# A change to a kernel

A Trainium2 kernel in raw Bass. Each change is traced through the code before it is run; then its result is given, and at the end why.

## The inputs

From the reference program:

~~~python
kernel_name = 'mk_prb_d2_jaxref_r8_ae8c75'
~~~

The reference program's inputs, by name, type and shape:

~~~text
L0_attn_x: float32 [1, 1024, 256]
L0_attn_W_K: float32 [16, 128, 256]
L0_attn_W_Q: float32 [16, 128, 256]
L0_attn_W_V: float32 [16, 128, 256]
L0_attn_W_O: float32 [256, 2048]
L0_ffn_w_fc: float32 [1024, 256]
L0_ffn_w_proj: float32 [256, 1024]
L1_attn_qkv_w: float32 [768, 256]
L1_attn_qkv_norm_w: float32 [256]
L1_attn_proj_w: float32 [256, 256]
L1_attn_proj_norm_w: float32 [256]
L1_attn_norm_w: float32 [256]
L1_attn_s: float32 [16]
L1_ffn_gate_weight: float32 [32, 256]
L1_ffn_gate_up_proj: float32 [32, 192, 256]
L1_ffn_down_proj: float32 [32, 256, 96]
L1_ffn_merge_groups: int32 [32]
L1_ffn_dominant_experts: int32 [8]
~~~

## The kernel

This version passes the check below. Parts that the changes do not touch are left out, as marked.

~~~python
from contextlib import ExitStack
import numpy as np
import concourse.bass as bass
from concourse import mybir
F32 = mybir.dt.float32
F32R = mybir.dt.float32r
BF16 = mybir.dt.bfloat16
I32 = mybir.dt.int32
ALU = mybir.AluOpType
ACT = mybir.ActivationFunctionType
AX = mybir.AxisListType
P = 128
class Order:
    def __init__(self, names, act, dve, banks):
        self.names, self.at, self.act, self.dve, a, d = names, {}, {}, {}, 0, 0
        self.bank = {name: n % banks if isinstance(banks, int) else banks[n] for n, name in enumerate(names)}
        self.last = {b: name for name, b in self.bank.items()}
        self.before = {}
        for n, name in enumerate(names):
            same = [x for x in names[:n] if self.bank[x] == self.bank[name]]
            self.before[name] = same[-1] if same else None
            a += any(name.startswith(x) for x in act)
# ... lines 23 to 28 left out
    def __init__(self, order, banks, g, a, d):
        self.order, self.banks, self.g, self.a, self.d = order, banks, g, a, d
    def bank(self, name):
        return self.banks[self.order.bank[name]]
    def ready(self, name):
        return self.g + self.order.at[name] + 1
    def acted(self, name):
        return self.a + self.order.act[name]
    def read(self, name):
        return self.d + self.order.dve[name]
class Memory:
    def __init__(self, nc, first, last):
        self.nc, self.next, self.last = nc, first, last
    def take(self, name, shape, dt=F32):
        size = 1
        for n in shape[1:]:
            size *= n
        size = (size * (2 if dt == BF16 else 4) + 31) // 32 * 32
        at, self.next = self.next, self.next + size
        assert self.next <= self.last, (name, self.next, self.last)
        return self.nc.alloc_sbuf_tensor_at(name, shape, dt, offset=at)
def transformer_kernel(nc, x, w_k, w_q, w_v, w_o, w_fc, w_proj, qkv_w, qkv_norm_w, proj_w, proj_norm_w, norm_w, decay,
                       gate_w, gate_up, down, merge, dominant, out, dbg=None):
    _, TOK, D = x.shape
    H, DH, _ = w_q.shape
    NT, KT = TOK // P, D // P
    PAIRS = H // 2
    F = w_fc.shape[0]
    FT_ = F // P
    CH = 512
    NCH = TOK // CH
    SCALE = float(DH) ** -0.5
    EPS_LN, EPS_BIT, EPS_F32, EPS_OUT = 1e-5, 1e-6, float(np.finfo(np.float32).eps), 1e-6
    QB = 128.0
    H1, D1 = decay.shape[0], D // decay.shape[0]
    E, I2, _ = gate_up.shape
    I = I2 // 2
    G = dominant.shape[0]
    HALF = H1 // 2
    ctx = ExitStack()
    with ctx:
        def sem(name):
            return ctx.enter_context(nc.semaphore(name))
# ... lines 72 to 88 left out
        ngamma = always.take("ngamma", [P, 4])
# ... lines 90 to 145 left out
        q1T = m.take("q1T", [P, 2, TOK])
        qdT = m.take("qdT", [P, 2, TOK])
        k1T = [m.take(f"k1T{n}", [P, 2, TOK]) for n in "eo"]
        causal = m.take("causal", [P, 4, 4, P])
        masked = m.take("masked", [P, 4, 4, P])
        dist = m.take("dist", [P, P])
# ... lines 152 to 154 left out
        negs_rows = m.take("negs_rows", [P, H1])
        kdecay = m.take("kdecay", [P, H1])
        normw = m.take("normw", [P, D])
        small = m.take("small", [P, 16])
        o1 = m.take("o1", [P, NT, D])
        state = m.take("state", [P, 2, P])
        state_new = m.take("state_new", [P, 2, P])
        kd = m.take("kd", [P, D])
        v1 = m.take("v1", [P, D])
        st_n = [m.take(f"st_n{n}", [P, KT, P], F32R) for n in "hl"]
        st_k = [m.take(f"st_k{n}", [P, 2, P]) for n in "eo"]
        st_q = m.take("st_q", [P, 2, P])
        st_qd = m.take("st_qd", [P, 2, P])
        graw = m.take("graw", [E, D])
        gT = [m.take(f"gT{n}", [P, KT, E], F32R) for n in "hl"]
        lg = m.take("lg", [P, NT, E])
        pb = m.take("pb", [P, NT, E])
        sel = m.take("sel", [P, NT, 2, E])
# ... lines 173 to 189 left out
        xn_dram = nc.dram_tensor("xn_scratch", [P, NT, D], F32)
        raw1_dram = nc.dram_tensor("raw1_scratch", [P, 8, D], F32)
        tern_dram = nc.dram_tensor("tern_scratch", [P, 8, D], BF16)
        sc = [ctx.enter_context(nc.psum_tensor(f"sc{n}", [P, 2, CH], F32)) for n in range(2)]
        tp = [ctx.enter_context(nc.psum_tensor(f"tp{n}", [P, CH], F32)) for n in range(2)]
        gp = [ctx.enter_context(nc.psum_tensor(f"gp{n}", [P, CH], F32)) for n in range(2)]
        S = {name: sem(name) for name in (
            "x_in x_in2 fc_in pr_in raws_in xq_step raw1_in tern1_done tern1_out tern1_step q_in kv_in o_in xq_in spill const_pool consts1 dve_step pool_step xn_done absum_done "
            "tern_done xq_done zero_done s_ready max_done exp_done rcp_done pn_done t_ready t_hi t_lo g_ready g_hi g_lo "
            "ffn_step ffn_pow l1_in sems_in tern_in gu_in dn_in r_ready r_act r_dve sums_done hq_done x2_done sel_done "
            "prep_done staged decays masks_done decay_in pb_done xvar_done pool_waits dve_waits state_done a_hi a_lo ma_done "
            "post_step y_done out_done").split()}
        (x_in, x_in2, fc_in, pr_in, raws_in, xq_step, raw1_in, tern1_done, tern1_out, tern1_step, q_in, kv_in, o_in, xq_in, spill, const_pool, consts1, dve_step, pool_step, xn_done,
         absum_done, tern_done, xq_done, zero_done, s_ready, max_done, exp_done, rcp_done, pn_done, t_ready, t_hi, t_lo,
         g_ready, g_hi, g_lo, ffn_step, ffn_pow, l1_in, sems_in, tern_in, gu_in, dn_in, r_ready, r_act, r_dve, sums_done,
         hq_done, x2_done, sel_done, prep_done, staged, decays, masks_done, decay_in, pb_done, xvar_done, pool_waits, dve_waits, state_done, a_hi,
         a_lo, ma_done, post_step, y_done, out_done) = S.values()
        XT = [f"XT{k * NCH + c}" for c in range(NCH) for k in range(KT)]
        QK = [f"{w}{a}{c}" for a in range(2) for w in "QK" for c in range(NCH)]
        V4 = [f"V{n}" for n in range(4)]
        T8 = [f"T{n}" for n in range(8)]
        ACT_READS = ("XT", "W", "Q", "K", "V", "AV", "FT", "F0", "F1", "H")
        DVE_READS = ("XT", "W", "Q", "K", "V", "AV", "FT", "H", "GM", "GN", "T", "O", "FP")
        START = Order(XT + ["Wq", "Wk", "GM", "Q00", "Q01", "Wv", "K00", "K01", "GN"] + T8, ACT_READS, DVE_READS, 2)
        BESIDE = {0: ["Q10"], 1: ["K10"], 2: ["V0"], 3: ["Q11"], 4: ["K11"], 5: ["V1"], 6: ["V2", "Wo"], 7: ["V3", ("AV01", 0, 2)],
                  8: [("AV01", 2, 4)], 9: [("AV01", 4, 6)], 10: [("AV01", 6, 8)], 11: [("AV00", 0, 2)], 12: [("AV00", 2, 4), "FT"],
                  13: ["Wq"], 14: ["Wk"], 15: ["Wv", ("AV11", 0, 2)]}
        WITH_TILES = ["Q10", "K10", "V0", "Q11", "K11", "V1", "V2", "Wo", "V3", "AV01", "AV00", "FT", "Wq", "Wk", "Wv", "AV11"]
        AFTER = ["F0", "F1", "K00", "Q00", "K01", "Q01", "O2", "AV10", "O3", "H0", "H1", "O0", "FP", "O1"]
        NAMES = WITH_TILES + AFTER
        BANKS = [n % 2 for n in range(len(WITH_TILES))] + [0, 2, 3, 1, 0, 2, 3, 1, 0, 2, 3, 1, 0, 2]
        NEXT_PAIR = ("Wq", "Wk", "Wv", "Q00", "K00", "Q01", "K01")
        here = [n for n, name in enumerate(NAMES) if name not in NEXT_PAIR]
        ROUND = Order(NAMES, ACT_READS, DVE_READS, BANKS)
        LAST = Order([NAMES[n] for n in here], ACT_READS, DVE_READS, [BANKS[n] for n in here])
        banks4 = [gp[0], gp[1], tp[0], tp[1]]
        start = Round(START, banks4, 0, 0, 0)
        def attention_round(u):
            return Round(LAST if isinstance(u, int) else ROUND, banks4, START.n + u * ROUND.n, START.na + u * ROUND.na,
                         START.nd + u * ROUND.nd)
        def reads_after(name):
            return min(o.nd - o.dve[name] for o in (START, ROUND) if name in o.at)
        def reads_after_bank(b):
            return min(o.nd - o.dve[o.last[b]] for o in (START, ROUND) if b in o.last)
        last_round = attention_round(PAIRS - 1)
        TILE = [NT - 1 - s % NT for s in range(2 * NT)]
        TG = [0]
        for i in TILE:
            TG.append(TG[-1] + (2 if i >= 4 else 1))
        NTG = TG[-1]
        LAG = 3
        FSTEPS = 11
        XSTEP = 2
        XSTEPS = 11
        L1_LOADS = 3 + 2 * KT + 2
        ACT1 = ("GT", "XA", "XB", "QA", "KA", "SL", "WG", "WD", "V", "GA", "OC", "OT")
        DVE1 = ("TQ", "TP", "GT", "XA", "LG", "XB", "QA", "KA", "SL", "WG", "WD", "KV", "UP", "WB", "SC", "ST", "OT", "PO")
        PRE1 = Order(["TQ0", "TQ1", "TQ2", "TP", "GT"] + [f"XA{c}" for c in range(4)] + ["LG"] + [f"XB{c}" for c in range(4)]
                     + [f"{n}{b}{c}" for n in ("QA", "KA") for b in range(2) for c in range(NCH)] + ["SL0", "SL1"], ACT1, DVE1, 4)
        ROUND1 = Order(["WG", "WD", "GA0", "UP0", "WB0", "KV", "V", "SC0", "SC1", "GA1", "UP1", "WB1", "SC2", "SC3",
                        "OC", "ST"], ACT1, DVE1, 4)
# ... lines 251 to 253 left out
        def round1(i):
            return Round(ROUND1, banks4, PRE1.n + i * ROUND1.n, PRE1.na + i * ROUND1.na, PRE1.nd + i * ROUND1.nd)
# ... lines 256 to 258 left out
        def widths(i):
            n = (i + 1) * P
            if n <= CH:
                return [(0, 0, max(n, 2 * P))]
            return [(0, 0, n // 2), (1, n // 2, n // 2)]
        def score_view(t, i):
            n = (i + 1) * P
            return t[:, 0, 0:n] if n <= CH else t[:, :, 0:n // 2]
        def prob_view(t, i):
            n = (i + 1) * P
            return t[:, 0:n] if n <= CH else t[:, 0:n].rearrange("p (b n) -> p b n", b=2)
        def chunk(t, c):
            return t[:, c * CH:(c + 1) * CH]
        def finished(s, r):
            names = [x_ if isinstance(x_, str) else x_[0] for x_ in BESIDE[s] if isinstance(x_, str) or x_[2] == 4 * (int(x_[0][3]) + 1)]
            return [x_ for x_ in names if x_ in r.order.at]
# ... lines 275 to 289 left out
            if name == "FT":
                return [t[:] for t in fxT]
            if name[0] == "H":
                c = int(name[1])
                return [t[:, 4 * c:4 * c + 4, :] for t in hT]
            raise KeyError(name)
        def as_shape(src, dst):
            n = 1
            for k in dst.shape[1:]:
                n *= k
            s = src[0:dst.shape[0], 0:n]
            return s if len(dst.shape) == 2 else s.rearrange("p (a b) -> p a b", b=dst.shape[2])
        @block.sync
        def _(sp):
            def load_kv(pair):
                for w, src in (("k", w_k), ("v", w_v)):
                    sp.dma_start(wraw[w][:], src[bass.ds(2 * pair, 2)].rearrange("a h d -> h a d")).then_inc(kv_in, 16)
            def load_q(pair):
                sp.dma_start(wraw["q"][:], w_q[bass.ds(2 * pair, 2)].rearrange("a h d -> h a d")).then_inc(q_in, 16)
            def load_o(pair):
                sp.dma_start(wraw["q"][:], w_o.rearrange("(m p) f -> p m f", p=P)[:, :, bass.ds(pair * 2 * DH, 2 * DH)])\
                  .then_inc(o_in, 16)
            def load_xq(t):
                sp.dma_start(xq_tile[:].rearrange("p (a d) -> p a d", a=1), xn_dram.ap()[:, bass.ds(t, 1), :]).then_inc(xq_in, 16)
            def load_raw1(t):
                sp.dma_start(raw1[:].rearrange("p (a d) -> p a d", a=1), raw1_dram.ap()[:, bass.ds(t, 1), :]).then_inc(raw1_in, 16)
            def store_tern1(t):
                sp.wait_ge(tern1_done, t + 1)
                sp.dma_start(tern_dram.ap()[:, bass.ds(t, 1), :], tern1_tile[:].rearrange("p (a d) -> p a d", a=1)).then_inc(tern1_out, 16)
            for c in range(NCH):
                tiles = slice(c * NT // NCH, (c + 1) * NT // NCH)
# ... lines 321 to 331 left out
            sp.wait_ge(xn_done, NT)
            sp.dma_start(xn_dram.ap(), xn[:]).then_inc(spill, 16)
            sp.wait_ge(raws_in, 32)
            sp.dma_start(raw1_dram.ap(), raw_l1[:]).then_inc(spill, 16)
            sp.wait_ge(spill, 32)
            load_xq(0)
            load_raw1(0)
            def prefetch(u, r, more):
                sp.wait_ge(g_ready, r.ready("Wo"))
                load_q(u + 1)
                sp.wait_ge(g_ready, r.ready("FT"))
                load_xq(u + 1)
                sp.wait_ge(g_ready, r.ready("Wq"))
                load_o(u + 1)
                if more:
                    sp.wait_ge(g_ready, r.ready("Wv"))
                    load_kv(u + 2)
                store_tern1(u)
                load_raw1(u + 1)
# ... lines 351 to 369 left out
            def load_expert(i):
                e = sp.value_load(dom[0:1, bass.ds(i, 1)], min_val=0, max_val=E - 1)
                sp.dma_start(raw_gu[:], gate_up[bass.ds(e, 1)].rearrange("a (m i) d -> (a i) m d", m=2)).then_inc(gu_in, 16)
                sp.dma_start(raw_dn[:], down[bass.ds(e, 1)].rearrange("a (m p) i -> (a p) m i", p=P)).then_inc(dn_in, 16)
# ... lines 374 to 383 left out
        def _(pool):
            n = [0]
            def link(ins):
                n[0] += 1
                ins.then_inc(pool_step, 1)
                pool.wait_ge(pool_step, n[0])
# ... lines 390 to 401 left out
            for c in range(NCH):
                tiles = slice(c * NT // NCH, (c + 1) * NT // NCH)
                pool.wait_ge(xvar_done, c + 1)
                nc.gpsimd.tensor_tensor(rstd[:, tiles], rstd[:, tiles], half[:, tiles], ALU.pow).then_inc(const_pool, 1)
            def normalise(u, s):
                pool.wait_ge(rcp_done, 2 * NT * u + s + 1)
                pool.sem_inc(pool_waits, 1)
                w = (TILE[s] + 1) * P
                nc.gpsimd.tensor_scalar(prob[s % 4][:, 0:w], prob[s % 4][:, 0:w], rinv[:, s % 4:s % 4 + 1], 1.0,
                                        ALU.mult, ALU.mult).then_inc(pn_done, 1)
            with pool.Fori(0, PAIRS) as u:
# ... lines 413 to 417 left out
                pool.wait_ge(raw1_in, 16 * (u + 1))
                nc.gpsimd.tensor_copy(thr_now[:], thr_l1[:, :, bass.ds(u, 1)]).then_inc(tern1_step, 1)
                pool.wait_ge(tern1_step, 3 * u + 1)
                pool.sem_inc(pool_waits, 1)
                nc.gpsimd.tensor_scalar(above1[:], raw1[:], thr_now[:, 0, 0:1], None, ALU.is_gt).then_inc(tern1_step, 1)
                nc.gpsimd.tensor_scalar(below1[:], raw1[:], thr_now[:, 1, 0:1], None, ALU.is_lt).then_inc(tern1_step, 1)
                pool.wait_ge(tern1_step, 3 * u + 3)
                pool.wait_ge(tern1_out, 16 * u)
                nc.gpsimd.tensor_tensor(tern1_tile[:], below1[:], above1[:], ALU.subtract).then_inc(tern1_done, 1)
                pool.wait_ge(ffn_step, FSTEPS * u + 4)
                nc.gpsimd.tensor_tensor(hrow[:, 0:1], hrow[:, 0:1], half[:, 0:1], ALU.pow).then_inc(ffn_pow, 1)
            pool.wait_ge(g_lo, last_round.read("O1"))
            link(nc.gpsimd.iota(dist[:], pattern=[[1, P]], base=0, channel_multiplier=-1, allow_small_or_imprecise_dtypes=True))
            link(nc.gpsimd.iota(small[:, 0:1], pattern=[[1, 1]], base=P, channel_multiplier=-1, allow_small_or_imprecise_dtypes=True))
            link(nc.gpsimd.iota(qdecay[:], pattern=[[0, 2], [1, P]], base=0, channel_multiplier=0, allow_small_or_imprecise_dtypes=True))
            link(nc.gpsimd.iota(iota_g[:], pattern=[[1, G]], base=0, channel_multiplier=0, allow_small_or_imprecise_dtypes=True))
            link(nc.gpsimd.memset(zero_b[:], 0.0))
            nc.gpsimd.memset(state[:], 0.0).then_inc(state_done, 2)
            link(nc.gpsimd.memset(blocks[:], 1.0))
            bv = blocks[:].rearrange("p (g d) -> p g d", d=D1)
            link(nc.gpsimd.affine_select(out=bv, in_=bv, compare_op=ALU.is_ge, fill=0.0, base=0,
                                         pattern=[[-D1, HALF], [0, D1]], channel_multiplier=1))
            link(nc.gpsimd.affine_select(out=bv, in_=bv, compare_op=ALU.is_ge, fill=0.0, base=D1 - 1,
                                         pattern=[[D1, HALF], [0, D1]], channel_multiplier=-1))
            nc.gpsimd.memset(top[:], 0.0).then_inc(consts1, 1)
            for k in range(2):
                pool.wait_ge(post_step, k + 1)
                nc.gpsimd.tensor_tensor(rows[:, k, :], rows[:, k, :], half[:], ALU.pow).then_inc(sums_done, 1)
            pool.wait_ge(masks_done, 1)
            cz = causal[:].rearrange("p a b t -> p (a b) t")
            nc.gpsimd.affine_select(out=cz, in_=cz, compare_op=ALU.is_ge, fill=0.0, base=0,
                                    pattern=[[0, H1], [1, P]], channel_multiplier=-1).then_inc(prep_done, 1)
            pool.wait_ge(r_dve, pre1.read("SL1"))
            pool.wait_ge(sel_done, 2)
            with pool.Fori(0, G) as i:
                r = round1(i)
                pool.wait_ge(r_ready, r.g)
                tok = bass.ds(i * P, P)
                for n_ in range(2):
                    nc.gpsimd.tensor_copy(st_n[n_][:], nT[n_][:, :, tok].bitcast(F32)).then_inc(staged, 1)
                for n_ in range(2):
                    nc.gpsimd.tensor_copy(st_k[n_][:], k1T[n_][:, :, tok]).then_inc(staged, 1)
                nc.gpsimd.tensor_copy(st_q[:], q1T[:, :, tok]).then_inc(staged, 1)
                nc.gpsimd.tensor_copy(st_qd[:], qdT[:, :, tok]).then_inc(staged, 1)
                nc.gpsimd.tensor_copy(st_hot[:].rearrange("e (a i) -> e a i", a=1), onehot[:, bass.ds(i, 1), :]).then_inc(staged, 1)
            for k in range(2):
                pool.wait_ge(y_done, k + 1)
                nc.gpsimd.tensor_tensor(rows[:, 2 + k, :], rows[:, 2 + k, :], half[:], ALU.pow).then_inc(sums_done, 1)
        @block.scalar
        def _(act):
            def high(names, r):
                for name in names:
                    act.wait_ge(g_ready, r.ready(name))
                    if name in ("F0", "F1"):
                        c = int(name[1])
                        nc.scalar.activation(chunk(h, c), r.bank(name)[:], ACT.Gelu, scale=ngamma[:, 0:1]).then_inc(g_hi, 1)
                        continue
                    dst = place(name, 0)[0]
                    nc.scalar.activation(dst, as_shape(r.bank(name), dst), ACT.Copy,
                                         scale=SCALE if name[0] == "Q" else 1.0).then_inc(g_hi, 1)
            def exp(u, s):
                act.wait_ge(max_done, 2 * NT * u + s + 1)
                if s >= 4:
                    act.wait_ge(t_ready, NTG * u + TG[s - 3])
                nc.scalar.activation(prob_view(prob[s % 4], TILE[s]), score_view(sc[s % 2], TILE[s]), ACT.Exp,
                                     bias=nmax[:, s % 4:s % 4 + 1], accum_out=rsum[:, s % 4:s % 4 + 1]).then_inc(exp_done, 1)
            def high_p(u, s):
                i = TILE[s]
                for b in range(TG[s + 1] - TG[s]):
                    w = min(4, i + 1 - 4 * b)
                    act.wait_ge(t_ready, NTG * u + TG[s] + b + 1)
                    q = (i % 4) * P
                    nc.scalar.activation(pT[i // 4][0][:, 4 * b:4 * b + w, q:q + P],
                                         tp[(TG[s] + b) % 2][:, 0:w * P].rearrange("p (j q) -> p j q", q=P),
                                         ACT.Copy).then_inc(t_hi, 1)
            def heads(u, r):
                for s in range(2 * NT):
                    if s >= 1:
                        high(finished(s - 1, r), r)
                    if s >= LAG:
                        high_p(u, s - LAG)
                    exp(u, s)
                high(finished(2 * NT - 1, r), r)
                for s in range(2 * NT - LAG, 2 * NT):
                    high_p(u, s)
                high(["AV11"], r)
            def magnitude(k, t):
                w = t.shape[1] * t.shape[2]
                if k:
                    act.wait_ge(absum_done, k)
                nc.scalar.activation(junk[:, 0:w].rearrange("p (a b) -> p a b", b=t.shape[2]), t, ACT.Abs,
                                     accum_out=absum[:, k:k + 1]).then_inc(absum_done, 1)
# ... lines 510 to 527 left out
            act.wait_ge(g_lo, last_round.read("O1"))
            act.wait_ge(l1_in, 16 * L1_LOADS)
            act.wait_ge(consts1, 1)
            act.wait_ge(decay_in, 1)
            for b in range(2):
                nc.scalar.activation(qdecay[:, b, :], qdecay[:, b, :], ACT.Exp, scale=colw[:, 6 + b:7 + b]).then_inc(decays, 1)
            nc.scalar.activation(kdecay[:], negs_rows[:], ACT.Exp, scale=small[:, 0:1]).then_inc(decays, 1)
            nc.scalar.activation(colw[:, 8:10], colw[:, 6:8], ACT.Exp, scale=float(P)).then_inc(decays, 1)
            for a in range(4):
                for b in range(2):
                    for c in range(2):
                        hh = HALF * b + 2 * a + c
                        last = nc.scalar.activation(causal[:, a, 2 * b + c, :], dist[:], ACT.Exp, scale=negs_rows[:, hh:hh + 1])
            last.then_inc(masks_done, 1)
            def high1(name, r):
                act.wait_ge(r_ready, r.ready(name))
                src = r.bank(name)
                if name == "GT":
                    d, scale = gT[0][:], 1.0
                elif name[:2] in ("XA", "XB"):
                    c = int(name[2])
                    k = c // NCH
                    d = (x2T if name[1] == "A" else nT)[0][:, k, (c % NCH) * CH:(c % NCH + 1) * CH]
                    scale = 1.0 if name[1] == "A" else colw[:, k:k + 1]
                elif name[:2] == "QA":
                    d, scale = q1T[:, int(name[2]), int(name[3]) * CH:(int(name[3]) + 1) * CH], ngamma[:, 2:3]
                elif name[:2] == "KA":
                    d, scale = k1T[0][:, int(name[2]), int(name[3]) * CH:(int(name[3]) + 1) * CH], colw[:, 12:13]
                elif name[:2] == "SL":
                    d, scale = chunk(selT, int(name[2])), 1.0
                elif name == "WG":
                    d, scale = guT[0][:].rearrange("p k m i -> p k (m i)"), 1.0
                elif name == "WD":
                    d, scale = dnT[0][:], 1.0
                else:
                    c = int(name[2])
                    k = c // NCH
                    d, scale = nT[0][:, k, (c % NCH) * CH:(c % NCH + 1) * CH], colw[:, 2 + k:3 + k]
                nc.scalar.activation(d, as_shape(src, d), ACT.Copy, scale=scale).then_inc(r_act, 1)
            for name in PRE1.names:
                if name == "LG":
                    continue
                if name[:2] == "QA" and name == "QA00":
                    act.wait_ge(sel_done, 1)
                    nc.scalar.activation(pb[:], lg[:], ACT.Exp).then_inc(pb_done, 1)
                if any(name.startswith(v) for v in ACT1):
                    high1(name, pre1)
            with act.Fori(0, G) as i:
                r = round1(i)
                high1("WG", r)
                high1("WD", r)
                for c in range(2):
                    name = f"GA{c}"
                    act.wait_ge(r_ready, r.ready(name))
                    act.wait_ge(r_dve, r.d - ROUND1.nd + ROUND1.dve[f"UP{c}"])
                    nc.scalar.activation(silu[:, c, :], r.bank(name)[0:I, :], ACT.Silu).then_inc(r_act, 1)
                    if c == 0:
                        act.wait_ge(r_ready, r.ready("V"))
                        nc.scalar.activation(v1[:], r.bank("V")[:, 0:D], ACT.Copy, scale=ngamma[:, 2:3]).then_inc(r_act, 1)
                    act.wait_ge(r_dve, r.read(f"WB{c}"))
                    act.wait_ge(ma_done, 2 * i + c + 1)
                    nc.scalar.activation(aT[0][:, c, :], actv[:, c, :], ACT.Copy).then_inc(a_hi, 1)
                act.wait_ge(r_ready, r.ready("OC"))
                nc.scalar.activation(o1[:, bass.ds(i, 1), :].rearrange("p a d -> p (a d)"), r.bank("OC")[:, 0:D], ACT.Copy, scale=float(D1) ** -0.5)\
                  .then_inc(r_act, 1)
            act.wait_ge(staged, 7 * G)
            for k in range(4):
                high1(f"OT{k}", post1)
        @block.vector
        def _(dve):
            n = [0]
            def link(ins, wait=True):
                n[0] += 1
                ins.then_inc(dve_step, 1)
                if wait:
                    dve.wait_ge(dve_step, n[0])
            def settle():
                dve.wait_ge(dve_step, n[0])
            def layer_stats(src, tiles=range(NT)):
                for t in tiles:
                    link(nc.vector.bn_stats(stats[:, t, :], src[:, t, :]), False)
                settle()
                for t in tiles:
                    link(nc.vector.bn_aggr(mv[:, t, :], stats[:, t, :]), False)
                settle()
            for c in range(NCH):
# ... lines 614 to 616 left out
                nc.vector.tensor_scalar(rstd[:, tiles[0]:tiles[-1] + 1], mv[:, tiles[0]:tiles[-1] + 1, 1], EPS_LN, None,
                                        ALU.add).then_inc(xvar_done, 1)
            for t in range(NT):
                if t % (NT // NCH) == 0:
# ... lines 621 to 623 left out
            def low(names, r):
                for name in names:
                    bank = r.bank(name)
                    if name[0] == "T":
                        c = int(name[1])
                        dve.wait_ge(g_ready, r.ready(name))
                        dst = fcT[:, :, 2 * c * P:2 * (c + 1) * P] if c < 4 else prT[:, 2 * (c - 4):2 * (c - 4) + 2, :]
                        nc.vector.tensor_copy(dst, bank[:].bitcast(BF16)[:, 0:CH].rearrange("p (a b) -> p a b", a=2)).then_inc(g_lo, 1)
                    elif name == "GM":
                        dve.wait_ge(g_ready, r.ready(name))
                        nc.vector.tensor_scalar(gamma[:, 0:2], bank[:, 0:2], 1.0 / (F * D), None, ALU.mult).then_inc(g_lo, 1)
                        dve.wait_ge(g_lo, r.read(name))
                        link(nc.vector.tensor_scalar(thr[:, 0:2], gamma[:, 0:2], EPS_BIT, 0.5, ALU.add, ALU.mult))
# ... lines 637 to 661 left out
            def tern(k, dst, src, w, sig):
                a = above[:, 0:w].rearrange("p (a b) -> p a b", b=src.shape[2])
                link(nc.vector.tensor_scalar(a, src, thr[:, k:k + 1], None, ALU.is_gt))
                ins = nc.vector.scalar_tensor_tensor(out=dst, in0=src, scalar=nthr[:, k:k + 1], in1=a, op0=ALU.is_lt,
                                                     op1=ALU.subtract)
                link(ins)
                if sig:
                    nc.vector.memset(hrow[:, 7:8], 0.0).then_inc(tern_done, 1)
# ... lines 670 to 676 left out
                def after(k):
                    dve.wait_ge(xq_step, XSTEPS * u + k)
# ... lines 679 to 708 left out
            def row_max(u, s):
                dve.wait_ge(s_ready, 2 * NT * u + s + 1)
                i = TILE[s]
                nc.vector.tensor_reduce(nmax[:, s % 4:s % 4 + 1], score_view(sc[s % 2], i), AX.X if i < 4 else AX.XY,
                                        ALU.max, negate=True).then_inc(max_done, 1)
            def recip(u, s):
                dve.wait_ge(exp_done, 2 * NT * u + s + 1)
                nc.vector.reciprocal(rinv[:, s % 4:s % 4 + 1], rsum[:, s % 4:s % 4 + 1]).then_inc(rcp_done, 1)
            def low_p(u, s):
                i = TILE[s]
                for b in range(TG[s + 1] - TG[s]):
                    w = min(4, i + 1 - 4 * b)
                    dve.wait_ge(t_hi, NTG * u + TG[s] + b + 1)
                    q = (i % 4) * P
                    nc.vector.tensor_tensor(pT[i // 4][1][:, 4 * b:4 * b + w, q:q + P],
                                            tp[(TG[s] + b) % 2][:, 0:w * P].rearrange("p (j q) -> p j q", q=P),
                                            pT[i // 4][0][:, 4 * b:4 * b + w, q:q + P].bitcast(F32),
                                            ALU.subtract).then_inc(t_lo, 1)
# ... lines 727 to 741 left out
                def did(ins, k):
                    ins.then_inc(ffn_step, 1)
                def after(k):
                    dve.wait_ge(ffn_step, FSTEPS * u + k)
# ... lines 746 to 770 left out
            def ffn_out(u, r):
                dve.wait_ge(g_ready, r.ready("FP"))
                dve.wait_ge(g_lo, r.read("FP") - 1)
                a = acc[:, bass.ds(u, 1), :].rearrange("p a d -> p (a d)")
                nc.vector.scalar_tensor_tensor(out=a, in0=r.bank("FP")[:, 0:D], scalar=ngamma[:, 1:2], in1=a, op0=ALU.mult,
                                               op1=ALU.add).then_inc(g_lo, 1)
                dve.wait_ge(g_lo, r.read("FP"))
# ... lines 778 to 821 left out
            def squares(src, junk_, k):
                for t in range(NT):
                    link(nc.vector.scalar_tensor_tensor(out=junk_[:, t, :], in0=src[:, t, :], scalar=1.0, in1=src[:, t, :],
                                                        op0=ALU.mult, op1=ALU.mult, accum_out=rows[:, k, t:t + 1]), False)
                settle()
# ... lines 827 to 840 left out
                def minus(hi, lo, scale=None):
                    s_ = as_shape(src, lo)
                    if scale is None:
                        return nc.vector.tensor_tensor(lo, s_, hi.bitcast(F32), ALU.subtract)
                    return nc.vector.scalar_tensor_tensor(out=lo, in0=s_, scalar=scale, in1=hi.bitcast(F32), op0=ALU.mult,
                                                          op1=ALU.subtract)
# ... lines 847 to 913 left out
                    def over_experts(v):
                        return v.rearrange("p (t a) -> p t a", a=1).to_broadcast([P, NT, E])
# ... lines 916 to 967 left out
        def _(pe):
            mm = nc.tensor.matmul
            def free(r, name):
                before = r.order.before[name]
                if before in r.order.read_by_dve:
                    pe.wait_ge(g_lo, r.read(before))
                elif before:
                    pe.wait_ge(g_hi, r.acted(before))
                elif r.order.bank[name] >= 2:
                    pe.wait_ge(t_lo, r.groups + NTG - (3 - r.order.bank[name]))
                elif r is not start:
                    pe.wait_ge(g_lo, r.d - reads_after_bank(r.order.bank[name]))
                return r.bank(name)
            def three(out, lhs, rhs, start, stop, **kw):
                mm(out, lhs[0], rhs[0], start=start, stop=False, **kw)
                mm(out, lhs[0], rhs[1], start=False, stop=False, **kw)
                return mm(out, lhs[1], rhs[0], start=False, stop=stop, **kw)
            def transposes(g, blocks_, idn, dt=None):
                for k, b in enumerate(blocks_):
                    last = nc.tensor.transpose(g[:, k * P:(k + 1) * P], b, idn)
                return last
            def w_transposes(w, r, pair):
                g = free(r, "W" + w)
                pe.wait_ge(*{"q": (q_in, 16 * (pair + 1)), "o": (o_in, 16 * (pair + 1))}.get(w, (kv_in, 32 * (pair + 1))))
                raw = wraw["q" if w == "o" else w]
                transposes(g, [raw[:, a, k * P:(k + 1) * P] for k in range(2) for a in range(2)], ident[:]).then_inc(g_ready, 1)
            def project(name, r):
                a, c = int(name[1]), int(name[2])
                g = free(r, name)
                w = wT[name[0].lower()]
                if name[1:] == "00":
                    pe.wait_ge(g_lo, r.read("W" + name[0].lower()))
                for k in range(KT):
                    last = three(g[:], [v[:, k, a * P:(a + 1) * P] for v in w],
                                 [v[:, k, c * CH:(c + 1) * CH] for v in xnT], k == 0, k == KT - 1)
                last.then_inc(g_ready, 1)
            def values(name, r):
                c = int(name[1])
                g = free(r, name)
                if name == "V0":
                    pe.wait_ge(g_lo, r.d - reads_after("Wv"))
                for t in range(2):
                    for k in range(KT):
                        last = three(g[:, t * 2 * P:(t + 1) * 2 * P], [v[:, k, (2 * c + t) * P:(2 * c + t + 1) * P] for v in xnT],
                                     [v[:, k, :] for v in wT["v"]], k == 0, k == KT - 1)
                last.then_inc(g_ready, 1)
# ... lines 1014 to 1030 left out
            def p_transposes(u, s, r):
                pe.wait_ge(pn_done, 2 * NT * u + s + 1)
                i = TILE[s]
                for b in range(TG[s + 1] - TG[s]):
                    k = TG[s] + b
                    if k >= 2:
                        pe.wait_ge(t_lo, NTG * u + k - 1)
                    else:
                        pe.wait_ge(g_lo, r.d - reads_after_bank(2 + k))
                    transposes(tp[k % 2], [prob[s % 4][:, j * P:(j + 1) * P] for j in range(4 * b, min(4 * b + 4, i + 1))],
                               ident[:]).then_inc(t_ready, 1)
            def attend(u, name, r, j0, j1):
                a, c = int(name[2]), int(name[3])
                J = 4 * (c + 1)
# ... lines 1045 to 1058 left out
            def outputs(name, r):
                c = int(name[1])
                g = free(r, name)
                if c in (0, NT // 4):
                    pe.wait_ge(g_lo, r.read("AV10" if c == 0 else "AV11"))
                for t in range(2):
                    for a in range(2):
                        q = (2 * c + t) * P
                        last = three(g[:, t * 2 * P:(t + 1) * 2 * P], [v[:, q:q + P] for v in zT[a]],
                                     [v[:, a, :] for v in wT["o"]], a == 0, a == 1)
                last.then_inc(g_ready, 1)
# ... lines 1070 to 1106 left out
            def heads(u, r):
                r.groups = NTG * u
                for s in range(2 * NT):
                    scores(u, s, r)
                    if s >= LAG:
                        p_transposes(u, s - LAG, r)
                    beside(u, r, s)
                for k in range(LAG):
                    p_transposes(u, 2 * NT - LAG + k, r)
                    attend(u, "AV11", r, 2 * k + 2, 2 * k + 4)
# ... lines 1117 to 1144 left out
            def after_heads(u, r):
                for name in AFTER:
                    if name not in r.order.at:
                        continue
                    if name[0] in "QK":
                        project(name, r)
                    elif name[0] == "A":
                        attend(u, name, r, 0, 4)
                    elif name[0] == "O":
                        outputs(name, r)
                    else:
                        ffn(name, u, r)
# ... lines 1157 to 1163 left out
            def free1(r, name):
                at, o, g, a, d = r.order.at[name], r.order, r.g, r.a, r.d
                if o.before[name]:
                    before = o.before[name]
                elif r is pre1:
                    return r.bank(name)
                else:
                    o = ROUND1
                    before = o.names[o.n - 4 + at]
                    a, d = a - o.na, d - o.nd
                if before in o.read_by_dve:
                    pe.wait_ge(r_dve, d + o.dve[before])
                else:
                    pe.wait_ge(r_act, a + o.act[before])
                return r.bank(name)
# ... lines 1179 to 1196 left out
            def token_transposes(name, src, done, base, r):
                c = int(name[2])
                g = free1(r, name)
                k, c = c // NCH, c % NCH
                pe.wait_ge(done, base + 4 * c + 4)
                transposes(g, [src[:, 4 * c + t, k * P:(k + 1) * P] for t in range(4)], ident[:]).then_inc(r_ready, 1)
# ... lines 1203 to 1211 left out
            for c in range(4):
                token_transposes(f"XB{c}", hq, hq_done, 0, pre1)
            pe.wait_ge(r_dve, pre1.read("XB3"))
            for name in [x_ for x_ in PRE1.names if x_[:2] in ("QA", "KA")]:
                b, c = int(name[2]), int(name[3])
                g = free1(pre1, name)
                o = (D if name[0] == "K" else 0) + b * P
                for k in range(KT):
                    for n_ in range(2):
                        last = mm(g[:], qkvT[:, k, o:o + P], nT[n_][:, k, c * CH:(c + 1) * CH], start=(k == 0 and n_ == 0),
                                  stop=(k == KT - 1 and n_ == 1))
                last.then_inc(r_ready, 1)
            pe.wait_ge(sel_done, 2)
            for c in range(NCH):
                g = free1(pre1, f"SL{c}")
                for t in range(4):
                    last = nc.tensor.transpose(g[0:2 * E, t * P:(t + 1) * P], sel[:, 4 * c + t, :, :].rearrange("p a e -> p (a e)"), ident[:])
                last.then_inc(r_ready, 1)
            pe.wait_ge(r_dve, PRE1.nd)
            pe.wait_ge(r_act, PRE1.na)
            def expert_weights(i, r):
                g = free1(r, "WG")
                pe.wait_ge(gu_in, 16 * (i + 1))
                for k in range(KT):
                    for m_ in range(2):
                        last = nc.tensor.transpose(g[:, (2 * k + m_) * I:(2 * k + m_ + 1) * I], raw_gu[:, m_, k * P:(k + 1) * P], ident[0:I, 0:I])
                last.then_inc(r_ready, 1)
                g = free1(r, "WD")
                pe.wait_ge(dn_in, 16 * (i + 1))
                for k in range(2):
                    last = nc.tensor.transpose(g[0:I, k * P:(k + 1) * P], raw_dn[:, k, :], ident[:])
                last.then_inc(r_ready, 1)
            def expert_hidden(i, r, c):
                for m_, name in enumerate((f"GA{c}", f"UP{c}")):
                    g = free1(r, name)
                    if c == 0 and m_ == 0:
                        pe.wait_ge(r_dve, r.read("WG"))
                    for k in range(KT):
                        last = three(g[0:I, :], [v[:, k, m_, :] for v in guT], [v[:, k, c * CH:(c + 1) * CH] for v in x2T],
                                     k == 0, k == KT - 1)
                    last.then_inc(r_ready, 1)
                g = free1(r, f"WB{c}")
                pe.wait_ge(staged, 7 * i + 7)
                mm(g[0:I, :], st_hot[:], selT[:, c * CH:(c + 1) * CH], start=True, stop=True).then_inc(r_ready, 1)
            def expert_out(i, r, c):
                pe.wait_ge(a_lo, 2 * i + c + 1)
                for t in range(4):
                    tt = 4 * c + t
                    last = three(sc[tt // 4][:, (tt // 2) % 2, (tt % 2) * D:(tt % 2 + 1) * D],
                                 [v[:, c, t * P:(t + 1) * P] for v in aT], [v[:] for v in dnT], False, False,
                                 skip_group_check=True)
                last.then_inc(ma_done, 1)
            def keys_values(i, r):
                pe.wait_ge(staged, 7 * i + 7)
                for m_, name in enumerate(("KV", "V")):
                    g = free1(r, name)
                    for k in range(KT):
                        for n_ in range(2):
                            last = mm(g[:, 0:D], st_n[n_][:, k, :], qkvT[:, k, (m_ + 1) * D:(m_ + 2) * D],
                                      start=(k == 0 and n_ == 0), stop=(k == KT - 1 and n_ == 1))
                    last.then_inc(r_ready, 1)
            def chunk_scores(i, r, k):
                g = free1(r, f"SC{k}")
                rows_ = slice(32 * k, 32 * k + 32)
                for b in range(2):
                    for c in range(2):
                        last = mm(g[:, (2 * b + c) * P:(2 * b + c + 1) * P], st_k[c][rows_, b, :], st_q[rows_, b, :],
                                  start=True, stop=True)
                last.then_inc(r_ready, 1)
            def chunk_out(i, r):
                g = free1(r, "OC")
                pe.wait_ge(state_done, 2 * i + 2)
                pe.wait_ge(r_act, r.acted("V"))
                for b in range(2):
                    mm(g[:, b * P:(b + 1) * P], st_qd[:, b, :], state[:, b, :], start=(b == 0), stop=False,
                       skip_group_check=True)
                pe.wait_ge(r_dve, r.read("SC3"))
                for k in range(4):
                    for b in range(2):
                        for c in range(2):
                            hh = HALF * b + 2 * k + c
                            last = mm(g[:, hh * D1:(hh + 1) * D1], masked[:, k, 2 * b + c, :], v1[:, hh * D1:(hh + 1) * D1],
                                      start=False, stop=(k == 3 and b == 1 and c == 1), skip_group_check=True)
                last.then_inc(r_ready, 1)
                g = free1(r, "ST")
                for b in range(2):
                    last = mm(g[:, b * P:(b + 1) * P], kd[:, b * P:(b + 1) * P], v1[:, b * P:(b + 1) * P], start=True, stop=True)
                last.then_inc(r_ready, 1)
            with pe.Fori(0, G) as i:
                r = round1(i)
# ... lines 1302 to 1312 left out
            for c in range(4):
                token_transposes(f"OT{c}", hq, hq_done, NT, post1)
            pe.wait_ge(r_dve, post1.read("OT3"))
            for c in range(4):
                g = free1(post1, f"PO{c}")
                for t in range(2):
                    q = (2 * c + t) * P
                    for k in range(KT):
                        for n_ in range(2):
                            last = mm(g[:, t * D:(t + 1) * D], nT[n_][:, k, q:q + P], p1T[:, k, :], start=(k == 0 and n_ == 0),
                                      stop=(k == KT - 1 and n_ == 1))
                last.then_inc(r_ready, 1)
_INS = ["L0_attn_x", "L0_attn_W_K", "L0_attn_W_Q", "L0_attn_W_V", "L0_attn_W_O", "L0_ffn_w_fc", "L0_ffn_w_proj",
        "L1_attn_qkv_w", "L1_attn_qkv_norm_w", "L1_attn_proj_w", "L1_attn_proj_norm_w", "L1_attn_norm_w", "L1_attn_s",
        "L1_ffn_gate_weight", "L1_ffn_gate_up_proj", "L1_ffn_down_proj", "L1_ffn_merge_groups", "L1_ffn_dominant_experts"]
_OUTS = [((1, 1024, 256), "float32")]
def kernel(**inputs):
# ... lines 1330 to 1335 left out
    for name in _INS:
        a = _np.ascontiguousarray(inputs[name])
        arrays[f"in_{name}_dram"] = a
        args.append(nc.dram_tensor(f"in_{name}_dram", a.shape, _mybir.dt.from_np(a.dtype), kind="ExternalInput").ap())
    for i, (shape, dtype) in enumerate(_OUTS):
        dt = _mybir.dt.from_np(_np.dtype(dtype))
        args.append(nc.dram_tensor(f"out_{i}_dram", shape, dt, kind="ExternalOutput").ap())
# ... lines 1343 to 1346 left out
~~~

## The check

Each version is built for the chip and then run in the instruction-level simulator with its race detector on. The run must end, and the outputs must be finite and agree with the reference within bounds. A version can fail by a data race, a semaphore race, a deadlock, NaN or inf, wrong values, a read of memory that it has not written, or a refusal by the build. The simulator fills memory that was never written with NaN and refuses most reads of bytes that still belong to an earlier tile.

## Change 1, to the kernel above

~~~diff
--- before.py
+++ after.py
@@ -161,9 +161,10 @@
         state_new = m.take("state_new", [P, 2, P])
         kd = m.take("kd", [P, D])
         v1 = m.take("v1", [P, D])
+        v_apart = m.take("v_apart", [P, 2, HALF * P])
         st_n = [m.take(f"st_n{n}", [P, KT, P], F32R) for n in "hl"]
         st_k = [m.take(f"st_k{n}", [P, 2, P]) for n in "eo"]
-        st_q = m.take("st_q", [P, 2, P])
+        st_q = m.take("st_q", [P, 2, 4, P])
         st_qd = m.take("st_qd", [P, 2, P])
         graw = m.take("graw", [E, D])
         gT = [m.take(f"gT{n}", [P, KT, E], F32R) for n in "hl"]
@@ -241,6 +242,7 @@
         FSTEPS = 11
         XSTEP = 2
         XSTEPS = 11
+        STAGED = 10
         L1_LOADS = 3 + 2 * KT + 2
         ACT1 = ("GT", "XA", "XB", "QA", "KA", "SL", "WG", "WD", "V", "GA", "OC", "OT")
         DVE1 = ("TQ", "TP", "GT", "XA", "LG", "XB", "QA", "KA", "SL", "WG", "WD", "KV", "UP", "WB", "SC", "ST", "OT", "PO")
@@ -293,6 +295,9 @@
                 c = int(name[1])
                 return [t[:, 4 * c:4 * c + 4, :] for t in hT]
             raise KeyError(name)
+        def diagonal(t, b):
+            first_ = t[:, b, 0:D1]
+            return bass.AP(first_.tensor, first_.offset, [first_.ap[0], [P + D1, HALF], [1, D1]])
         def as_shape(src, dst):
             n = 1
             for k in dst.shape[1:]:
@@ -432,6 +437,8 @@
             link(nc.gpsimd.iota(qdecay[:], pattern=[[0, 2], [1, P]], base=0, channel_multiplier=0, allow_small_or_imprecise_dtypes=True))
             link(nc.gpsimd.iota(iota_g[:], pattern=[[1, G]], base=0, channel_multiplier=0, allow_small_or_imprecise_dtypes=True))
             link(nc.gpsimd.memset(zero_b[:], 0.0))
+            link(nc.gpsimd.memset(v_apart[:], 0.0))
+            link(nc.gpsimd.memset(st_q[:], 0.0))
             nc.gpsimd.memset(state[:], 0.0).then_inc(state_done, 2)
             link(nc.gpsimd.memset(blocks[:], 1.0))
             bv = blocks[:].rearrange("p (g d) -> p g d", d=D1)
@@ -457,7 +464,9 @@
                     nc.gpsimd.tensor_copy(st_n[n_][:], nT[n_][:, :, tok].bitcast(F32)).then_inc(staged, 1)
                 for n_ in range(2):
                     nc.gpsimd.tensor_copy(st_k[n_][:], k1T[n_][:, :, tok]).then_inc(staged, 1)
-                nc.gpsimd.tensor_copy(st_q[:], q1T[:, :, tok]).then_inc(staged, 1)
+                for a in range(4):
+                    two = slice(2 * D1 * a, 2 * D1 * (a + 1))
+                    nc.gpsimd.tensor_copy(st_q[two, :, a, :], q1T[two, :, tok]).then_inc(staged, 1)
                 nc.gpsimd.tensor_copy(st_qd[:], qdT[:, :, tok]).then_inc(staged, 1)
                 nc.gpsimd.tensor_copy(st_hot[:].rearrange("e (a i) -> e a i", a=1), onehot[:, bass.ds(i, 1), :]).then_inc(staged, 1)
             for k in range(2):
@@ -537,7 +546,7 @@
                 for b in range(2):
                     for c in range(2):
                         hh = HALF * b + 2 * a + c
-                        last = nc.scalar.activation(causal[:, a, 2 * b + c, :], dist[:], ACT.Exp, scale=negs_rows[:, hh:hh + 1])
+                        last = nc.scalar.activation(causal[:, 2 * b + c, a, :], dist[:], ACT.Exp, scale=negs_rows[:, hh:hh + 1])
             last.then_inc(masks_done, 1)
             def high1(name, r):
                 act.wait_ge(r_ready, r.ready(name))
@@ -583,14 +592,18 @@
                     nc.scalar.activation(silu[:, c, :], r.bank(name)[0:I, :], ACT.Silu).then_inc(r_act, 1)
                     if c == 0:
                         act.wait_ge(r_ready, r.ready("V"))
-                        nc.scalar.activation(v1[:], r.bank("V")[:, 0:D], ACT.Copy, scale=ngamma[:, 2:3]).then_inc(r_act, 1)
+                        nc.scalar.activation(v1[:], r.bank("V")[:, 0:D], ACT.Copy, scale=ngamma[:, 2:3])
+                        for b in range(2):
+                            last_ = nc.scalar.activation(diagonal(v_apart, b), r.bank("V")[:, b * P:(b + 1) * P].rearrange(
+                                "p (h d) -> p h d", d=D1), ACT.Copy, scale=ngamma[:, 2:3])
+                        last_.then_inc(r_act, 1)
                     act.wait_ge(r_dve, r.read(f"WB{c}"))
                     act.wait_ge(ma_done, 2 * i + c + 1)
                     nc.scalar.activation(aT[0][:, c, :], actv[:, c, :], ACT.Copy).then_inc(a_hi, 1)
                 act.wait_ge(r_ready, r.ready("OC"))
                 nc.scalar.activation(o1[:, bass.ds(i, 1), :].rearrange("p a d -> p (a d)"), r.bank("OC")[:, 0:D], ACT.Copy, scale=float(D1) ** -0.5)\
                   .then_inc(r_act, 1)
-            act.wait_ge(staged, 7 * G)
+            act.wait_ge(staged, STAGED * G)
             for k in range(4):
                 high1(f"OT{k}", post1)
         @block.vector
@@ -1251,7 +1264,7 @@
                                      k == 0, k == KT - 1)
                     last.then_inc(r_ready, 1)
                 g = free1(r, f"WB{c}")
-                pe.wait_ge(staged, 7 * i + 7)
+                pe.wait_ge(staged, STAGED * (i + 1))
                 mm(g[0:I, :], st_hot[:], selT[:, c * CH:(c + 1) * CH], start=True, stop=True).then_inc(r_ready, 1)
             def expert_out(i, r, c):
                 pe.wait_ge(a_lo, 2 * i + c + 1)
@@ -1262,7 +1275,7 @@
                                  skip_group_check=True)
                 last.then_inc(ma_done, 1)
             def keys_values(i, r):
-                pe.wait_ge(staged, 7 * i + 7)
+                pe.wait_ge(staged, STAGED * (i + 1))
                 for m_, name in enumerate(("KV", "V")):
                     g = free1(r, name)
                     for k in range(KT):
@@ -1272,12 +1285,7 @@
                     last.then_inc(r_ready, 1)
             def chunk_scores(i, r, k):
                 g = free1(r, f"SC{k}")
-                rows_ = slice(32 * k, 32 * k + 32)
-                for b in range(2):
-                    for c in range(2):
-                        last = mm(g[:, (2 * b + c) * P:(2 * b + c + 1) * P], st_k[c][rows_, b, :], st_q[rows_, b, :],
-                                  start=True, stop=True)
-                last.then_inc(r_ready, 1)
+                mm(g[:], st_k[k % 2][:, k // 2, :], st_q[:, k // 2, :, :], start=True, stop=True).then_inc(r_ready, 1)
             def chunk_out(i, r):
                 g = free1(r, "OC")
                 pe.wait_ge(state_done, 2 * i + 2)
@@ -1287,11 +1295,10 @@
                        skip_group_check=True)
                 pe.wait_ge(r_dve, r.read("SC3"))
                 for k in range(4):
-                    for b in range(2):
-                        for c in range(2):
-                            hh = HALF * b + 2 * k + c
-                            last = mm(g[:, hh * D1:(hh + 1) * D1], masked[:, k, 2 * b + c, :], v1[:, hh * D1:(hh + 1) * D1],
-                                      start=False, stop=(k == 3 and b == 1 and c == 1), skip_group_check=True)
+                    for a in range(4):
+                        b, h_ = k // 2, 2 * a + k % 2
+                        last = mm(g[:, b * P:(b + 1) * P], masked[:, k, a, :], v_apart[:, b, h_ * P:(h_ + 1) * P],
+                                  start=False, stop=(k == 3 and a == 3), skip_group_check=True)
                 last.then_inc(r_ready, 1)
                 g = free1(r, "ST")
                 for b in range(2):
~~~

### Trace

1. The hunks, in order.
- New `v_apart` [P, 2, HALF*P]; `st_q` grows from [P,2,P] to [P,2,4,P]; later `m.take` offsets move.
- `STAGED = 10`.
- `diagonal(t, b)`: a hand-built access pattern on `v_apart`.
- GpSimd: two linked memsets, `v_apart` and `st_q`.
- GpSimd loop: one `st_q` copy becomes four partition-sliced copies, each incrementing `staged`.
- ScalarE: `causal` index becomes `[2*b+c, a]`.
- ScalarE loop: the `v1` copy loses its increment; two `v_apart` copies follow, the last incrementing `r_act`.
- ScalarE and TensorE `staged` waits use `STAGED`.
- `chunk_scores`: four row-tile matmuls become one with 128 rows and 512 columns.
- `chunk_out`: sixteen matmuls of width P against `v_apart`.

2. Sizes. D = 256. The old code pairs `rows_ = slice(32*k, 32*k+32)` with heads `HALF*b + 2*k + c`, so D1 = 16, H1 = 16, HALF = 8. `tok = ds(i*P, P)` over G gives G = 8. `v_apart` takes 2·1024·4 = 8192 bytes per partition. `st_q` goes from 1024 to 4096 bytes. Growth is 11264 bytes. The bounds of `m` and several takes are left out, so the total cannot be formed; the assert in `Memory.take` stays an open question.

3. `staged`. Old increments per trip: 2+2+1+1+1 = 7, matching `7*i+7`. New: 2+2+4+1+1 = 10. TensorE waits for 10 at i=0, 20 at i=1, 50 at i=4 and 80 at i=7. ScalarE waits for 80. Every wait is at the full count of a trip. Can the next trip's increments fill an earlier wait? Trip i+1 starts behind `pool.wait_ge(r_ready, r.g)`, which needs all `r_ready` increments of TensorE's round i, and that round holds the wait for 10(i+1). The VectorE loop (`low1`) is partly left out, so any `staged` wait there is unseen. The printed waits agree with the count.

4. `st_q` writers. The memset covers all of it and `link` waits on `pool_step` before the next GpSimd instruction. It comes after `pool.wait_ge(g_lo, last_round.read("O1"))`, the wait that opens this memory region. The copies use `two` = 0:32, 32:64, 64:96, 96:128, with source and destination on the same partitions and shape [32, 2, 128] on both sides. They write disjoint partitions and disjoint slots. Off-diagonal slots keep zero. The overwrite in trip i+1 is behind `r_ready >= r.g`, which includes the `SC` increments attached to the matmuls themselves.

5. Scores. Group k has c = k%2 and b = k//2. The stationary operand is `st_k[c][:, b, :]`, [128,128]; the moving one is `st_q[:, b, :, :]`, 4×128 = 512 contiguous columns; the output is one bank. Slot a is zero outside rows 32a..32a+32, so column block a equals the old `st_k[c][rows_, b]` × `st_q[rows_, b]` with k = a. The head is 8b+2a+c. `causal[:, 2b+c, a]` now holds the decay of that head: for k=0, heads 0,2,4,6; for k=3, heads 9,11,13,15. The `affine_select` uses `[0, H1]` over the merged axis, so it ignores the order. The `r_ready` count per group stays one. The operands are finite, so the zeros contribute zero.

6. `diagonal`. Start is `t[:, b, 0]`, step P+D1 = 144, count 8. Head h lands at 144h..144h+16, that is block h, columns 16h..16h+16. The last element is 7·144+15 = 1023, inside the 1024 of half b. Dim 0 is `first_.ap[0]`, so partitions come from dim 0 only. The source is [128, 8, 16] out of PSUM, fp32 into SBUF on ScalarE, a legal pairing. The memset of `v_apart` is ordered before it: ScalarE passes `act.wait_ge(consts1, 1)`, incremented after the linked memsets.

7. Output matmuls. `masked[:, k, a, :]` is head 8b+2a+c; `h_ = 2a + k%2` picks block h_ of half b, nonzero only in columns 16h_..16h_+16 of `g[:, b*P:(b+1)*P]`, the old columns `hh*D1`. Accumulation: b=0 `start=True` clears the bank's bits, b=1 overwrites columns 128..256, so all 256 columns have their bits set and the sixteen matmuls add. The values match the old ones.

8. Overwrite of `v_apart` and `v1` across rounds. Round i+1's copies sit behind `act.wait_ge(r_ready, r.ready("V"))`, a count past `OC` and `ST` of round i. That orders them after TensorE's reads.

9. Completion of `v1`. It was covered by its own `.then_inc(r_act, 1)`. Now the increment sits on the third activation. Readers: TensorE in `ST`, after `pe.wait_ge(r_act, r.acted("V"))` in `chunk_out`. `r_act` still rises once for `V`, so `acted` counts hold. Does the wait cover `v1` and the b=0 copy? The Trainium skill page "PSUM — Partial Sum Buffer" states that the ScalarE queue is strict FIFO and that an engine-attached update fires on that instruction's completion. It does not state in words that earlier activations have completed by then. The kernel already depends on this with `last.then_inc(masks_done, 1)` after sixteen activations, which by itself proves nothing on the chip. What the code shows: the three activations write disjoint bytes, none reads another's output, and they are full-tile streams on the same partitions of one FIFO datapath. The last one starts two instructions after `v1`'s copy. Further, `ST` is issued after `OC` and behind `free1(r, "ST")`. The residual risk is small but is the weakest ordering in the change.

10. PSUM bank of `V`. ROUND1 position 6 gives bank 2, next used by `UP1` (position 10). `V` is not in DVE1 (`KV` does not prefix it), so `free1` waits on `r_act >= acted("V")`, now raised by the last of the three PSUM reads. Only ScalarE reads the bank meanwhile. A deadlock check: nothing new waits inside the trio, and the ScalarE order GA0, V, GA1 is unchanged.

11. Removed blocks. The old inner loops of `chunk_scores` and `chunk_out` held no waits; `free1`, `state_done`, `r_act` and `SC3` waits all remain. The memset of `state` keeps its increment of 2, now two links later.

12. Weighing. The index change is consistent across `causal`, scores, `masked` and `v_apart`. No printed line gives a certain fault. The possible ones, by order met: the space assert at build (11 KiB more, total not formable), then a stale `staged` constant in unseen VectorE lines, then the `v1` write with no increment of its own. That last access is the riskiest visible one, closed by `last_.then_inc(r_act, 1)` together with `pe.wait_ge(r_act, r.acted("V"))`. The forecast is a pass.

Verdict before the run: it passes the check (chance of passing: 80 in 100).

### Result

The version failed with a data race.

~~~text
RaceCondition: Serialization hazard (Pool instruction with Q7 core 2 reading SBUF partitions 32-47 then Pool instruction with Q7 core 0 reading SBUF partitions 32-47): the earlier instruction is Pool instruction #213 and engine Pool is only synchronized with Pool instructions through #208 when the current instruction issues; two Q7 cores both reading, or both writing, the same 16 SBUF partitions at the same time can corrupt data and hang the Pool engine (seen on trn2 hardware). Make the Pool engine wait for the earlier instruction's completion before it issues the current one.
Earlier instruction:
I-570 :  PL TensorCopy out=[dt.float32@st_ko_162_set:[[256, 128], [1, 256]]] in=[dt.float32@k1To_142_set:R[Pool_tmp_571][[2048, 128], [1024, 2], [1, 128]]]  update:S[staged]++1
Current instruction:
I-576 :  PL TensorCopy out=[dt.float32@st_q_163_set+32896:[[1024, 32], [512, 2], [1, 128]]] in=[dt.float32@q1T_139_set:R[Pool_tmp_581][[2048, 32], [1024, 2], [1, 128]]]  update:S[staged]++1
~~~

## Trying a fix

Q7 cores are counted from an operand's start partition. The earlier instruction, Pool #213, copies all 128 partitions into `st_k` "o", so core 2 reads 32-47. The current one is the `st_q` copy with a=1: offset 32896 = 32*1024 + 128, rows 32:64, so core 0 reads 32-47. Pool is synchronized only through #208. The change's `two` slices with a=1, 2, 3 set this off; disjoint slots do not help against full-width neighbours. The same slip stands behind the slices, where the full `st_qd` copy gives 32-47 back to core 2. Pool needs a completion wait on each side: `staged` at 10i+4 (2+2 copies), then at 10i+8. Between the slices none is needed, since their partitions are disjoint. A first wait placed after a=0 could still count 10i+4.

~~~diff
--- before.py
+++ after.py
@@ -465,7 +465,9 @@
                 for n_ in range(2):
                     nc.gpsimd.tensor_copy(st_k[n_][:], k1T[n_][:, :, tok]).then_inc(staged, 1)
+                pool.wait_ge(staged, STAGED * i + 4)
                 for a in range(4):
                     two = slice(2 * D1 * a, 2 * D1 * (a + 1))
                     nc.gpsimd.tensor_copy(st_q[two, :, a, :], q1T[two, :, tok]).then_inc(staged, 1)
+                pool.wait_ge(staged, STAGED * i + 8)
                 nc.gpsimd.tensor_copy(st_qd[:], qdT[:, :, tok]).then_inc(staged, 1)
                 nc.gpsimd.tensor_copy(st_hot[:].rearrange("e (a i) -> e a i", a=1), onehot[:, bass.ds(i, 1), :]).then_inc(staged, 1)
~~~

Both borders between full-width and sliced copies now wait for every copy issued before them in the trip. Each wait counts all increments issued so far, and later ones are ordered behind it, so `staged` gains no race and no deadlock; the total stays 10 per trip. The space assert was evidently passed. What remains is a hidden second fault: the `v1` copy without its own increment, or a left-out `staged` wait on VectorE. Both look unlikely. Chance of passing: 85 in 100.

The patched version passed the check.

The pass confirms that the two waits close the reported overlap; the patched version was not run on a chip. It is a cure: Pool waits for completion where full-width and sliced copies meet. It gives up the overlap of copies across those two borders, and the first wait also holds the `a = 0` slice, whose cores keep their partitions. No run tested the second wait alone. The printed lines show no other place to mend.

## Why change 1 failed

The rule that decides the case comes from the message: two Q7 cores must not both read, or both write, the same 16 partitions at once, even in different tensors. The Trainium skill page "GPSIMD Engine Reference" adds that consecutive GpSimd instructions are no barrier between cores. Before the change every copy in this loop started at partition 0, so each core kept its own partitions. The hazard is real on trn2.

The trace in hindsight. Step 4 fell short: "They write disjoint partitions and disjoint slots." is true, but it compares the four copies only with each other and by bytes. It looked neither at the full-width copies on either side of them nor at which core serves a slice that starts off partition 0.

Step 12's "No printed line gives a certain fault" is false, since the staging loop is printed in full, and the forecast of a pass fell with it. It ranked the `v1` write as "the riskiest visible one". The patched version keeps `last_.then_inc(r_act, 1)`, `v_apart` and the larger `st_q`, so neither that write nor the space assert stopped its simulator run.

The counts of steps 2, 3, 6 and 10 hold: 11264 bytes, 10 increments, last element 1023, bank 2.

To carry over. When a change leaves neighbouring GpSimd compute instructions whose operands start at different partitions, work out which Q7 core serves each 16 partitions, counting from each operand's start partition. Where two different cores would both read, or both write, the same partitions, even in different tensors, GpSimd must wait for the earlier instruction's completion before it issues the later one.
